# RWKV time mixing, six local-attention transformer layers, and a final norm

A Trainium2 kernel in raw Bass, and a series of changes to it. Each change is traced through the code, then its result is given.

The kernel runs three stages over 2048 tokens in 16 tiles of 128: a time-mixing recurrence, six layers of windowed attention with a gated feed-forward, and a final normalisation. The layer stage is a software pipeline of `step` calls over 96 tile-layers, in which each step projects one tile, attends on earlier ones and runs feed-forward work on tile pairs, with `alive` choosing the parts. The tensor engine fills PSUM banks, the scalar and vector engines evacuate and transform them, Pool builds shifted inputs and rotary tables, and the sync queue loads weights and spreads values. One set of weight buffers such as `w_ffn` serves all layers and is reloaded when counts show that the previous layer's readers have finished. Within a stage, order between engines, and between Pool instructions whose cores could overlap, comes from explicit semaphore counts.

## The inputs

The reference program's inputs, by name, type and shape:

~~~text
L0_attn_x: float32 [1, 2048, 128]
L0_attn_time_maa_x: float32 [128]
L0_attn_time_maa_w: float32 [128]
L0_attn_time_maa_k: float32 [128]
L0_attn_time_maa_v: float32 [128]
L0_attn_time_maa_r: float32 [128]
L0_attn_time_maa_g: float32 [128]
L0_attn_time_maa_w1: float32 [128, 160]
L0_attn_time_maa_w2: float32 [5, 32, 128]
L0_attn_time_decay: float32 [128]
L0_attn_time_decay_w1: float32 [128, 64]
L0_attn_time_decay_w2: float32 [64, 128]
L0_attn_time_faaaa: float32 [2, 64]
L0_attn_Wr: float32 [128, 128]
L0_attn_Wk: float32 [128, 128]
L0_attn_Wv: float32 [128, 128]
L0_attn_Wg: float32 [128, 128]
L0_attn_Wo: float32 [128, 128]
L0_attn_ln_w: float32 [128]
L0_attn_ln_b: float32 [128]
L0_ffn_Wqkv: float32 [6, 128, 3072]
L0_ffn_q_scale: float32 [6, 64]
L0_ffn_k_scale: float32 [6, 64]
L0_ffn_Wo: float32 [6, 1024, 128]
L0_ffn_ln_g: float32 [6, 128]
L0_ffn_ln_b: float32 [6, 128]
L0_ffn_W1: float32 [6, 128, 682]
L0_ffn_b1: float32 [6, 682]
L0_ffn_W2: float32 [6, 341, 128]
L0_ffn_b2: float32 [6, 128]
~~~

## The kernel

This version passes the check below. Parts that the changes do not touch are left out, as marked.

~~~python
from contextlib import ExitStack
import numpy as np
import concourse.bass as bass
from concourse import mybir
F32 = mybir.dt.float32
BF16 = mybir.dt.bfloat16
I32 = mybir.dt.int32
ALU = mybir.AluOpType
ACT = mybir.ActivationFunctionType
AX = mybir.AxisListType
TOKENS, DIM = 2048, 128
TILE = 128
TILES = TOKENS // TILE
HEADS, HEAD = 16, 64
PAIRS = HEADS // 2
INNER = HEADS * HEAD
DEPTH = 6
WINDOW = 32
BLOCKS = TILE // WINDOW
FFN = int(DIM * 4 * 2 / 3)
CHUNKS = [(0, 128), (128, 128), (256, FFN - 256)]
NC_ = len(CHUNKS)
STEPS = DEPTH * TILES
QK_SCALE = 8.0
LN_EPS = 1e-5
GROUP_EPS = 1e-5 * 8 ** 2
R_HEADS, R_HEAD = 2, 64
MIXES, LORA, DECAY_LORA = 5, 32, 64
MASKED = [0, 1, 2, 4, 8, 16]
MASKED_BIT = -1e30
V_MAA_X, V_MAA, V_DECAY, V_BONUS = 0, 1, 6, 7
F_W1, F_G, F_B = 0, 2 * NC_ * 128, 2 * NC_ * 128 + 1
F_W2 = F_G + 16
F_B1A = F_W2 + NC_ * DIM
F_B1G, F_B2 = F_B1A + NC_, F_B1A + 2 * NC_
F_COLS = F_B2 + 1
IN_W2 = 2 * FFN
IN_G = IN_W2 + NC_ * DIM
IN_B1A = IN_G + 2
ROOT_SCALE = 3 / 8
def after(engine, semaphore, count):
    if not isinstance(count, int) or count > 0:
        engine.wait_ge(semaphore, count)
def stand_alone(engine, passed):
    engine.sem_inc(passed, 1)
ROOT_OPS = 9
def inverse_root(dve, ops, x, bound, y, work, magic, done, before):
    for i in ops:
        if i:
            dve.wait_ge(done, before + i)
        if i == 0:
# ... lines 52 to 64 left out
        elif i == 7:
            op = dve.tensor_tensor(work[1], work[0], bound, ALU.mult)
        else:
            op = dve.scalar_tensor_tensor(y, work[1], 1.5, y, ALU.add, ALU.mult)
        op.then_inc(done, 1)
def tile_of(n):
    return n % TILES
def layer_of(n):
    return n // TILES
def columns(n, count=1):
    return bass.ds(tile_of(n) * TILE + 1, TILE * count)
def columns_before(n, count=1):
    return bass.ds(tile_of(n) * TILE, TILE * count)
def build(nc, x, vectors, mix_w1, mix_w2, decay_w1, decay_w2, r_weights, r_norm, wqkv, wo, ffn, qk_scales,
          positions, carry, ident, band, level_masks, out):
    with ExitStack() as ctx:
        def sb(name, shape, dtype=F32):
            return ctx.enter_context(nc.sbuf_tensor(name, shape, dtype))
        def sem(name):
            return ctx.enter_context(nc.semaphore(name))
# ... lines 85 to 95 left out
        w_o = sb("w_o", [128, PAIRS, DIM])
        w_ffn = sb("w_ffn", [128, F_COLS])
        scales = sb("scales", [128, DEPTH, 4, HEAD])
        where = sb("where", [128, TILES, 4, HEAD])
        carry_scale = sb("carry_scale", [128, 1])
        proj_a = ctx.enter_context(nc.psum_tensor("proj_a", [128, 2, 512], F32))
        proj_b = ctx.enter_context(nc.psum_tensor("proj_b", [128, 2, 512], F32))
        att = ctx.enter_context(nc.psum_tensor("att", [128, 2, 512], F32))
        turn = ctx.enter_context(nc.psum_tensor("turn", [128, 2, 512], F32))
        constants_in = sem("constants_in")
        passed = sem("passed")
        constants_made = sem("constants_made")
        x_in = [sem(f"x_in{g}") for g in range(4)]
        tables_in = sem("tables_in")
        q_in, k_in, v_in, wo_in, up_in, down_in = (
            sem(k) for k in ("q_in", "k_in", "v_in", "wo_in", "up_in", "down_in"))
        def load_projection(sp, layer, j):
            part = slice(INNER * j, INNER * j + INNER)
            sp.dma_start(w_qkv[:, part], wqkv[layer, :, part]).then_inc((q_in, k_in, v_in)[j], 16)
        def load_wo(sp, layer):
            sp.dma_start(w_o[:, :, :], wo[layer].rearrange("(p i) o -> i p o", i=128)).then_inc(wo_in, 16)
        def load_up(sp, layer):
            for half in range(2):
                sp.dma_start(w_ffn[:, NC_ * 128 * half:NC_ * 128 * half + FFN],
                             ffn[layer, :, FFN * half:FFN * half + FFN]).then_inc(up_in, 16)
            sp.dma_start(w_ffn[:, F_G:F_G + 2], ffn[layer, :, IN_G:IN_G + 2]).then_inc(up_in, 16)
        def load_down(sp, layer):
            sp.dma_start(w_ffn[:, F_W2:F_W2 + NC_ * DIM], ffn[layer, :, IN_W2:IN_W2 + NC_ * DIM]).then_inc(down_in, 16)
            sp.dma_start(w_ffn[:, F_B1A:F_COLS], ffn[layer, :, IN_B1A:IN_B1A + 2 * NC_ + 1]).then_inc(down_in, 16)
        time_mix(nc, ctx, locals())
        layers(nc, ctx, locals())
        last_norm(nc, ctx, locals())
def time_mix(nc, ctx, given):
    x, vectors, mix_w1, mix_w2, decay_w1, decay_w2, r_weights, r_norm, ident, band, level_masks = (
        given[k] for k in ("x", "vectors", "mix_w1", "mix_w2", "decay_w1", "decay_w2", "r_weights", "r_norm",
                           "ident", "band", "level_masks"))
    xa, xb, x_tok, identity, identity_bf, band_f, band_bf, averager, ones, minus_half = (
        given[k] for k in ("xa", "xb", "x_tok", "identity", "identity_bf", "band_f", "band_bf", "averager",
                           "ones", "minus_half"))
    proj_a, proj_b, att, turn = (given[k] for k in ("proj_a", "proj_b", "att", "turn"))
    constants_in, constants_made, x_in, passed = (
# ... lines 137 to 141 left out
    with ExitStack() as own:
        def sb(name, shape, dtype=F32):
            return own.enter_context(nc.sbuf_tensor(name, shape, dtype))
        def sem(name):
            return ctx.enter_context(nc.semaphore(name))
# ... lines 147 to 211 left out
        LEVELS = 7
        def levels_of(buffer, b):
            return buffer[:, :].rearrange("p (m two b) -> p m two b", two=2, b=b)
        def run(engine, step):
            step(-1, 1, True, False, False)
            step(0, 0, True, True, False)
            with engine.Fori(0, (TILES - 2) // 2) as half:
                step(half * 2 + 1, 1, True, True, True)
                step(half * 2 + 2, 0, True, True, True)
            step(TILES - 1, 1, False, True, True)
            step(TILES, 0, False, False, True)
# ... lines 223 to 228 left out
        with nc.Block() as block:
# ... lines 230 to 254 left out
            def _(pool):
                pool.memset(w2_wide[:, :, :], 0.0).then_inc(zeroed, 1)
                pool.memset(averager[:, :], 1.0 / DIM).then_inc(constants_made, 1)
                pool.memset(ones[:, :], 1.0).then_inc(constants_made, 1)
                pool.memset(minus_half[:, :], -0.5).then_inc(constants_made, 1)
                pool.wait_ge(constants_made, 3)
                with pool.Fori(0, TILES) as c:
                    pool.wait_ge(s_ve, c * 2 + 2)
                    pool.tensor_tensor(rstd[:, :], var_eps[:, :], minus_half[:, 0:R_HEADS], ALU.pow).then_inc(s_pow, 1)
                    pool.wait_ge(s_ve2, c + 1)
                    pool.tensor_tensor(rstd2[:, :], var_eps2[:, :], minus_half[:, 0:1], ALU.pow).then_inc(s_pow2, 1)
            @block.scalar
            def _(act):
# ... lines 268 to 272 left out
                act.wait_ge(weights_in, 16 * 7)
                def step(i, odd, mix_next, weigh, finish):
                    m, p, e = i + 1, 1 - odd, i - 1
                    if mix_next:
# ... lines 277 to 298 left out
                    if mix_next:
                        act.wait_ge(s_lora2, m + 1)
                        after(act, s_decay, m)
                        act.activation(rate[:, :], lora_rate, ACT.Exp, bias=vec[:, V_DECAY:V_DECAY + 1]).then_inc(s_rate, 1)
                        act.wait_ge(s_rate, m + 1)
                        act.activation(decay_one[p][:, :], rate[:, :], ACT.Exp, scale=-1.0).then_inc(s_decay, 1)
                    if finish:
                        act.wait_ge(s_oturn, e + 1)
# ... lines 307 to 309 left out
            def _(dve):
# ... lines 311 to 321 left out
                def scale_level(c, j, odd):
# ... lines 323 to 337 left out
                    dve.tensor_tensor(decay[j][:, :], d_v[:, :, 0], d_v[:, :, 1], ALU.mult).then_inc(s_scaled, 1)
                def step(i, odd, mix_next, weigh, finish):
                    m, p, e = i + 1, 1 - odd, i - 1
                    here = xb[:, bass.ds(m * TILE + 1, TILE)] if mix_next else None
                    def add_levels(blocks):
                        dve.wait_ge(s_cut, i + 1)
                        for q in blocks:
                            part = slice(WINDOW * q, WINDOW * q + WINDOW)
                            dve.tensor_reduce(coef[part, :, part], cut[part, :, :, :].rearrange("p h l t -> p h t l"),
                                              AX.X, ALU.add).then_inc(s_coef, 1)
# ... lines 348 to 387 left out
                    if mix_next:
                        dve.wait_ge(s_mix_up, m + 1)
                        wide = proj_a[:, :, :].rearrange("p a b -> p (a b)")[:, 0:MIXES * TILE].rearrange(
                            "p (s t) -> p s t", s=MIXES)
                        dve.tensor_tensor(share[:, :, :], wide, maa, ALU.add).then_inc(s_add, 1)
                    if weigh:
                        scale_level(i, 4, odd)
# ... lines 395 to 425 left out
                    if finish:
                        dve.wait_ge(s_mom2, e + 1)
                        dve.tensor_scalar(var_eps2[:, :], moments2[:, 1:2], LN_EPS, None, ALU.add).then_inc(s_ve2, 1)
                    if weigh:
                        add_levels((2, 3))
# ... lines 431 to 466 left out
            def _(pe):
# ... lines 468 to 478 left out
                def level(j, r_buffer, odd):
                    for h in range(R_HEADS):
                        rows = slice(R_HEAD * h, R_HEAD * h + R_HEAD)
                        for q in range(BLOCKS):
                            cols = slice(WINDOW * q, WINDOW * q + WINDOW)
                            mm = pe.matmul(att[cols, h, WINDOW * j:WINDOW * j + WINDOW], kf[odd][rows, cols],
                                           r_buffer[rows, cols], start=True, stop=True)
                    mm.then_inc(s_level, 1)
                def near_level(i, j, odd):
                    pe.wait_ge(s_scaled, i * 3 * LEVELS + 3 * (j - 1))
                    stand_alone(pe, passed)
                    level(j, rf[odd], odd)
                def step(i, odd, mix_next, weigh, finish):
                    m, p, e = i + 1, 1 - odd, i - 1
                    if weigh:
# ... lines 494 to 499 left out
                    def mix_up(streams_now):
                        for j in streams_now:
                            if j < 4:
                                pe.matmul(proj_a[:, 0, TILE * j:TILE * j + TILE], w2_wide[:, j, :], mix[:, :],
                                          start=True, stop=True)
                            else:
                                pe.matmul(proj_a[:, 1, 0:TILE], w2_wide[0:LORA, 4, :], mix_last[:, :],
                                          start=True, stop=True).then_inc(s_mix_up, 1)
# ... lines 508 to 589 left out
def layers(nc, ctx, given):
# ... lines 591 to 600 left out
    with ExitStack() as own:
        def sb(name, shape, dtype=F32):
            return own.enter_context(nc.sbuf_tensor(name, shape, dtype))
        def sem(name):
            return ctx.enter_context(nc.semaphore(name))
        TWO = 2 * TILE
# ... lines 607 to 623 left out
        row_max = sb("row_max", [128, HEADS])
        logits = sb("logits", [128, 2, PAIRS, 2 * WINDOW])
        probs = sb("probs", [128, PAIRS, 2, 2 * WINDOW])
        mass = sb("mass", [128, HEADS])
        inv_mass = sb("inv_mass", [128, HEADS])
        p_t = sb("p_t", [128, PAIRS, TILE])
        heads_out = sb("heads_out", [128, PAIRS, 2, HEAD])
        o_t = sb("o_t", [128, PAIRS, TILE])
        shift_f = sb("shift_f", [128, TWO])
        dev = sb("dev", [128, TWO])
        dev_sq = sb("dev_sq", [128, TWO])
        var_f = sb("var_f", [128, 2])
        rstd_f = sb("rstd_f", [128, 2])
        rstd_diag = sb("rstd_diag", [128, 2, TILE])
        norm_n = sb("norm_n", [128, TWO])
        normed = sb("normed", [128, TWO])
        gelu = sb("gelu", [128, NC_, TWO])
        hidden = sb("hidden", [128, NC_, TWO])
        cleared, centre_made = sem("cleared"), sem("centre_made")
        shifted = sem("shifted")
        table_made = sem("table_made")
        q_projected, k_projected, v_projected = sem("q_projected"), sem("k_projected"), sem("v_projected")
        squared = [sem("q_squared"), sem("k_squared")]
        summed = [sem("q_summed"), sem("k_summed")]
        rooted = sem("rooted")
        united = [sem("q_united"), sem("k_united")]
        alonged = [sem("q_alonged"), sem("k_alonged")]
        acrossed = [sem("q_acrossed"), sem("k_acrossed")]
        rotated_in = [sem("q_rotated"), sem("k_rotated")]
        q_turned, q_laid = sem("q_turned"), sem("q_laid")
        k_turned, k_laid, k_carried = sem("k_turned"), sem("k_laid"), sem("k_carried")
        v_laid, v_spread = sem("v_laid"), sem("v_spread")
        scored, maxed, centred, weighed = sem("scored"), sem("maxed"), sem("centred"), sem("weighed")
        massed, mass_inverted = sem("massed"), sem("mass_inverted")
        p_turned, p_laid, mixed, scaled_out = sem("p_turned"), sem("p_laid"), sem("mixed"), sem("scaled_out")
        o_turned, o_laid, attended, xb_ready = sem("o_turned"), sem("o_laid"), sem("attended"), sem("xb_ready")
        f_shifted, dev_made, deviated, dev_squared = (
            sem(k) for k in ("f_shifted", "dev_made", "deviated", "dev_squared"))
        var_made, var_kept, rstd_made, rstd_laid, rstd_spread, scaled_f, normed_f = (
            sem(k) for k in ("var_made", "var_kept", "rstd_made", "rstd_laid", "rstd_spread", "scaled_f", "normed_f"))
        widened, gelued, gated, narrowed, xa_ready = (
            sem(k) for k in ("widened", "gelued", "gated", "narrowed", "xa_ready"))
        XA_BASE = 8
        FIRST, ROUNDS = 7, 44
        def by_head(bank):
            return bank[:, :, :].rearrange("p a (h e) -> p (a h) e", e=HEAD)
        def halves(buffer):
            return buffer[:, :, :].rearrange("p h (two e) -> p h two e", two=2)
        def up_out(i):
            return (bank_b[:, 0, :], bank_b[:, 1, :], bank_t[:, 1, :])[i]
        def alive(s):
            pair = s - 3 - (1 - s % 2)
            return {"p": 0 <= s + 1 < STEPS, "a": 0 <= s < STEPS, "b": 0 <= s - 1 < STEPS, "next": 0 <= s + 2 < STEPS,
                    "norm": s % 2 == 1 and 0 <= pair < STEPS, "up": s % 2 == 0 and 0 <= pair < STEPS,
                    "down": s % 2 == 1 and 0 <= s - 5 < STEPS}
        def run(engine, step):
            for s in range(-1, FIRST):
                step(s, (s - 5) // 2 if s % 2 else (s - 6) // 2, s % 2, alive(s))
            with engine.Fori(0, ROUNDS) as i:
                step(i * 2 + FIRST, i + 1, 1, alive(FIRST + 2))
                step(i * 2 + FIRST + 1, i + 1, 0, alive(FIRST + 3))
            for s in range(FIRST + 2 * ROUNDS, STEPS + 4):
                step(s, (s - 5) // 2 if s % 2 else (s - 6) // 2, s % 2, alive(s))
        with nc.Block() as block:
            @block.sync
            def _(sp):
                def spread(m, odd):
# ... lines 691 to 695 left out
                    for par in range(2):
# ... lines 697 to 699 left out
                        for w in range(BLOCKS):
# ... lines 701 to 703 left out
                            sp.dma_start(v_win[odd][base:base + WINDOW, w, :], before).then_inc(v_spread, 16)
                def load_when(load, semaphore, count, layer, *part):
                    sp.wait_ge(semaphore, count)
                    stand_alone(sp, passed)
                    load(sp, layer, *part)
# ... lines 709 to 711 left out
                with sp.Fori(0, 5) as i:
                    spread(i * 2 + 5, 1)
                    spread(i * 2 + 6, 0)
                with sp.Fori(1, DEPTH) as layer:
                    first = layer * TILES
                    load_when(load_projection, q_projected, first, layer, 0)
                    load_when(load_projection, k_projected, first, layer, 1)
                    load_when(load_projection, v_projected, 2 * first, layer, 2)
                    spread(first - 1, 1)
                    spread(first, 0)
                    load_when(load_wo, attended, first, layer)
                    spread(first + 1, 1)
                    spread(first + 2, 0)
                    load_when(load_up, widened, layer * (NC_ * TILES // 2), layer)
                    spread(first + 3, 1)
                    spread(first + 4, 0)
                    load_when(load_down, xa_ready, layer * (TILES // 2) + XA_BASE, layer)
                    with sp.Fori(0, 5) as i:
                        spread(first + i * 2 + 5, 1)
                        spread(first + i * 2 + 6, 0)
                spread(STEPS - 1, 1)
            @block.gpsimd
            def _(pool):
                pool.wait_ge(tables_in, 48)
                def shift_input(m, odd, pairs_done):
                    after(pool, v_projected, 2 * (m - 1))
                    pool.wait_ge(xa_ready, XA_BASE + pairs_done)
                    pool.tensor_copy(shift_a[odd][0:64, :], xa[0:64, columns(m)]).then_inc(shifted, 1)
                    pool.tensor_copy(shift_a[odd][64:128, :], xa[64:128, columns_before(m)]).then_inc(shifted, 1)
                    pool.wait_ge(shifted, 2 * m + 2)
                def cross(j, p, odd):
                    pool.wait_ge(united[j], p + 1)
                    after(pool, rotated_in[j], p)
                    u, a = halves(unit[j]), halves(across[j])
                    for half in range(2):
                        table = turns[odd][:, 2 * j + 1, 32 * half:32 * half + 32].unsqueeze(1).broadcast_to(
                            [128, HEADS, 32])
                        pool.tensor_tensor(a[:, :, 1 - half, :], u[:, :, half, :], table, ALU.mult)\
                            .then_inc(acrossed[j], 1)
                def add_turned(j, p):
                    pool.wait_ge(alonged[j], p + 1)
                    pool.wait_ge(acrossed[j], 2 * p + 2)
                    after(pool, (q_turned, k_turned)[j], 2 * p)
                    pool.tensor_tensor(rotated[j][:, :, :], along[j][:, :, :], across[j][:, :, :],
                                       ALU.add).then_inc(rotated_in[j], 1)
                shift_input(0, 0, -XA_BASE + 1)
                def step(s, h, odd, live):
                    p, mine = s + 1, 1 - odd
                    if live["p"]:
                        after(pool, alonged[1], p - 1)
                        after(pool, acrossed[1], 2 * (p - 1))
                        after(pool, alonged[0], p - 1)
                        pool.tensor_tensor(turns[mine][:, :, :], where[:, tile_of(p), :, :], scales[:, layer_of(p), :, :],
                                           ALU.mult).then_inc(table_made, 1)
                        pool.wait_ge(table_made, p + 1)
                    if live["norm"]:
                        pool.wait_ge(xb_ready, s - 1)
                        after(pool, dev_made, h + 1)
                        after(pool, rotated_in[1], p if live["p"] else STEPS)
                        after(pool, rstd_made, h + 1)
                        pool.tensor_copy(shift_f[0:64, :], xb[0:64, columns(s - 3, 2)]).then_inc(f_shifted, 1)
                        pool.tensor_copy(shift_f[64:128, :], xb[64:128, columns_before(s - 3, 2)]).then_inc(f_shifted, 1)
                        pool.wait_ge(f_shifted, 2 * (h + 2))
                    if live["next"]:
                        shift_input(s + 2, odd, h - 4 if odd else h - 3)
                    if live["p"]:
                        cross(0, p, mine)
                        pool.tensor_tensor(along[0][:, :, :], unit[0][:, :, :],
                                           turns[mine][:, 0, :].unsqueeze(1).broadcast_to([128, HEADS, HEAD]),
                                           ALU.mult).then_inc(alonged[0], 1)
                        add_turned(0, p)
                        cross(1, p, mine)
                    if live["norm"]:
                        pool.wait_ge(var_kept, h + 2)
                        after(pool, rstd_laid, 2 * (h + 1))
                        pool.tensor_tensor(rstd_f[:, :], var_f[:, :], minus_half[:, 0:2], ALU.pow).then_inc(rstd_made, 1)
                    if live["p"]:
                        add_turned(1, p)
                run(pool, step)
            @block.scalar
            def _(act):
                def step(s, h, odd, live):
                    p, a, b, mine = s + 1, s, s - 1, 1 - odd
                    def square(j):
                        act.wait_ge((q_projected, k_projected)[j], p + 1)
                        after(act, summed[j], p)
                        act.activation(squares[j][:, :, :], by_head((bank_a, bank_b)[j]), ACT.Square)\
                            .then_inc(squared[j], 1)
                    if live["down"]:
                        act.wait_ge(down_in, (layer_of(s - 5) + 1) * 32)
                        for i, (_, size) in enumerate(CHUNKS):
                            act.wait_ge(widened, NC_ * h + i + 1)
                            after(act, gated, NC_ * h)
                            act.activation(gelu[0:size, i, :], up_out(i)[0:size, TWO:], ACT.Gelu,
                                           bias=w_ffn[0:size, F_B1G + i:F_B1G + i + 1]).then_inc(gelued, 1)
                    if live["b"]:
                        for j in range(2):
                            act.wait_ge(p_turned, 2 * b + j + 1)
                            after(act, mixed, 2 * b)
                            act.copy(p_t[:, 4 * j:4 * j + 4, :], bank_s[:, j, :].rearrange("p (a t) -> p a t", t=TILE))\
                                .then_inc(p_laid, 1)
                    if live["up"]:
                        act.wait_ge(rstd_made, h + 2)
                        after(act, rstd_spread, h + 1)
                        for j in range(2):
                            act.activation(rstd_diag[:, j, :], identity[:, :], ACT.Copy, scale=rstd_f[:, j:j + 1])\
                                .then_inc(rstd_laid, 1)
                    if live["p"]:
                        square(0)
                    if live["up"]:
                        act.wait_ge(scaled_f, h + 2)
                        act.wait_ge(up_in, (layer_of(s - 4) + 1) * 48)
                        after(act, widened, NC_ * (h + 1))
                        act.activation(normed[:, :], norm_n[:, :], ACT.Identity, bias=w_ffn[:, F_B:F_B + 1],
                                       scale=w_ffn[:, F_G:F_G + 1]).then_inc(normed_f, 1)
                    if live["p"]:
                        square(1)
                    if live["a"]:
                        for j in range(2):
                            act.wait_ge(q_turned, 2 * a + j + 1)
                            after(act, scored, 2 * a)
                            act.copy(q_t[:, 4 * j:4 * j + 4, :], bank_t[:, j, :].rearrange("p (a t) -> p a t", t=TILE))\
                                .then_inc(q_laid, 1)
                        for j in range(2):
# ... lines 836 to 854 left out
                    if live["a"]:
                        for par in range(2):
                            act.wait_ge(centred, 2 * a + par + 1)
                            after(act, p_turned, 2 * a)
                            after(act, massed, a)
                            act.activation(probs[:, :, par, :], logits[:, par, :, :], ACT.Exp).then_inc(weighed, 1)
                    if live["norm"]:
                        act.wait_ge(dev_made, h + 2)
# ... lines 863 to 868 left out
            def _(dve):
                dve.memset(k_t[:, :, 0:WINDOW], 0.0).then_inc(cleared, 1)
                dve.memset(v_tok[1][TILE - WINDOW:TILE, :, :, :], 0.0).then_inc(cleared, 1)
                dve.sem_inc(xa_ready, XA_BASE)
                dve.memset(magic[:, :, :], float(np.array(0x5F3759DF, np.int32).view(np.float32))).then_inc(centre_made, 1)
                dve.tensor_tensor(centre[:, :], identity[:, :], averager[:, :], ALU.subtract).then_inc(centre_made, 1)
                dve.wait_ge(centre_made, 2)
                dve.wait_ge(cleared, 2)
                dve.wait_ge(tables_in, 48)
                def step(s, h, odd, live):
                    p, a, b, mine = s + 1, s, s - 1, 1 - odd
                    def sum_squares(j):
                        dve.wait_ge(squared[j], p + 1)
                        after(dve, rooted, ROOT_OPS * p)
                        dve.tensor_reduce(sums[:, j, :], squares[j][:, :, :], AX.X, ALU.add).then_inc(summed[j], 1)
                    def divide_out(par):
                        dve.wait_ge(mixed, 2 * b + par + 1)
                        dve.wait_ge(mass_inverted, b + 1)
                        after(dve, o_turned, 2 * b)
                        dve.tensor_tensor(heads_out[:, :, par, :], bank_s[:, par, :].rearrange("p (a e) -> p a e", e=HEAD),
                                          inv_mass[:, :].rearrange("p (a b) -> p a b", b=2)[:, :, par].unsqueeze(2)
                                          .broadcast_to([128, PAIRS, HEAD]), ALU.mult).then_inc(scaled_out, 1)
                    def unite(j):
                        dve.wait_ge(rooted, ROOT_OPS * p + ROOT_OPS)
                        after(dve, alonged[j], p)
                        after(dve, acrossed[j], 2 * p)
                        dve.tensor_tensor(unit[j][:, :, :], by_head((bank_a, bank_b)[j]),
                                          inv_norm[:, j, :].unsqueeze(2).broadcast_to([128, HEADS, HEAD]),
                                          ALU.mult).then_inc(united[j], 1)
                    if live["b"]:
                        dve.wait_ge(weighed, 2 * b + 2)
                        after(dve, mass_inverted, b)
                        dve.tensor_reduce(mass[:, :], probs[:, :, :, :].rearrange("p a b c -> p (a b) c"), AX.X,
                                          ALU.add).then_inc(massed, 1)
                        dve.wait_ge(massed, b + 1)
                        after(dve, scaled_out, 2 * b)
                        dve.reciprocal(inv_mass[:, :], mass[:, :]).then_inc(mass_inverted, 1)
                    if live["down"]:
                        for i, (_, size) in enumerate(CHUNKS):
                            dve.wait_ge(gelued, NC_ * h + i + 1)
                            after(dve, narrowed, h)
                            dve.scalar_tensor_tensor(hidden[0:size, i, :], up_out(i)[0:size, 0:TWO],
# ... lines 911 to 930 left out
                    if live["a"]:
                        for par in range(2):
                            heads = slice(PAIRS * par, PAIRS * par + PAIRS)
                            scores = bank_s[:, par, :].rearrange("p (a c) -> p a c", a=PAIRS)
                            dve.wait_ge(scored, 2 * a + par + 1)
                            dve.tensor_reduce(row_max[:, heads], scores, AX.X, ALU.max).then_inc(maxed, 1)
                            dve.wait_ge(maxed, 2 * a + par + 1)
                            after(dve, weighed, 2 * a)
                            dve.tensor_tensor(logits[:, par, :, :], scores,
                                              row_max[:, heads].unsqueeze(2).broadcast_to([128, PAIRS, 2 * WINDOW]),
                                              ALU.subtract).then_inc(centred, 1)
                    if live["p"]:
                        dve.wait_ge(united[1], p + 1)
                        dve.wait_ge(table_made, p + 1)
                        after(dve, rotated_in[1], p)
                        dve.tensor_tensor(along[1][:, :, :], unit[1][:, :, :],
# ... lines 947 to 963 left out
            def _(pe):
                pe.wait_ge(centre_made, 2)
                mask_first, mask_other = 0, 1
                def transposes(bank, buffer, j, signal):
                    for i in range(4 * j, 4 * j + 4):
                        mm = pe.transpose(bank[:, TILE * (i % 4):TILE * (i % 4) + TILE], buffer[:, TILE * i:TILE * i + TILE],
                                          identity[:, :])
                    mm.then_inc(signal, 1)
# ... lines 972 to 976 left out
                def step(s, h, odd, live):
                    p, a, b, mine = s + 1, s, s - 1, 1 - odd
                    def widen(i):
                        size = CHUNKS[i][1]
                        for half in range(2):
                            col = F_W1 + NC_ * 128 * half + 128 * i
                            mm = pe.matmul(up_out(i)[0:size, TWO * half:TWO * half + TWO], w_ffn[:, col:col + size],
                                           normed[:, :], start=True, stop=True)
                        mm.then_inc(widened, 1)
                    if live["b"]:
                        pe.wait_ge(weighed, 2 * b + 2)
                        for j in range(2):
                            transposes(bank_s[:, j, :], probs_flat, j, p_turned)
                    if live["p"]:
                        pe.wait_ge(shifted, 2 * p + 2)
                        pe.wait_ge(q_in, (layer_of(p) + 1) * 16)
                        after(pe, v_laid, p)
                        stand_alone(pe, passed)
# ... lines 995 to 1001 left out
                    if live["p"]:
                        pe.wait_ge(k_in, (layer_of(p) + 1) * 16)
                        after(pe, united[1], p)
                        if odd:
# ... lines 1006 to 1016 left out
                    if live["a"]:
                        pe.wait_ge(rotated_in[0], a + 1)
                        after(pe, xb_ready, b)
                        stand_alone(pe, passed)
                        transposes(bank_t[:, 0, :], rotated_flat[0], 0, q_turned)
                        if live["down"]:
                            pe.wait_ge(gated, NC_ * (h + 1))
                        transposes(bank_t[:, 1, :], rotated_flat[0], 1, q_turned)
                    if live["b"]:
# ... lines 1026 to 1037 left out
                    if live["a"]:
                        pe.wait_ge(rotated_in[1], a + 1)
                        for j in range(2):
                            pe.wait_ge(q_laid, 2 * a + j + 1)
# ... lines 1042 to 1069 left out
                    if live["p"]:
                        pe.wait_ge(squared[0], p + 1)
                        pe.wait_ge(united[0], p + 1)
                        pe.wait_ge(v_in, (layer_of(p) + 1) * 16)
                        stand_alone(pe, passed)
                        for par in range(2):
                            pe.matmul(bank_a[:, par, :].rearrange("p (a e) -> p a e", a=PAIRS), shift_a[mine][:, :],
                                      values[:, par, :, :], start=True, stop=True).then_inc(v_projected, 1)
                        pe.wait_ge(united[1], p + 1)
                        stand_alone(pe, passed)
                    if live["down"]:
                        pe.wait_ge(gated, NC_ * (h + 1))
                        for i, (_, size) in enumerate(CHUNKS):
                            mm = pe.matmul(bank_b[:, 1, 0:TWO], w_ffn[0:size, F_W2 + DIM * i:F_W2 + DIM * i + DIM],
                                           hidden[0:size, i, :], start=(i == 0), stop=(i == NC_ - 1))
                        mm.then_inc(narrowed, 1)
                    if live["norm"]:
                        pe.wait_ge(f_shifted, 2 * (h + 2))
                        pe.matmul(bank_b[:, 0, 0:TWO], centre[:, :], shift_f[:, :], start=True, stop=True)\
                            .then_inc(dev_made, 1)
# ... lines 1090 to 1097 left out
                    if live["b"]:
                        pe.wait_ge(wo_in, (layer_of(b) + 1) * 16)
                        for a_ in range(PAIRS):
                            if a_ % 4 == 0:
# ... lines 1102 to 1114 left out
def last_norm(nc, ctx, given):
    xa, x_tok, identity, out, att, turn = (given[k] for k in ("xa", "x_tok", "identity", "out", "att", "turn"))
    minus_half = given["minus_half"]
    GROUP = 4
    with ExitStack() as own:
        def sb(name, shape, dtype=F32):
            return own.enter_context(nc.sbuf_tensor(name, shape, dtype))
        def sem(name):
            return ctx.enter_context(nc.semaphore(name))
# ... lines 1124 to 1132 left out
        with nc.Block() as block:
            @block.tensor
            def _(pe):
                for g in range(TILES // GROUP):
                    for j in range(GROUP):
                        t = GROUP * g + j
                        mm = pe.transpose(banks[g][:, DIM * j:DIM * j + DIM], xa[:, 1 + TILE * t:1 + TILE * t + TILE],
                                          identity[:, :])
                    mm.then_inc(l_turned, 1)
            @block.vector
            def _(dve):
                for g in range(TILES // GROUP):
# ... lines 1145 to 1154 left out
                    dve.wait_ge(l_moment, GROUP * g + GROUP)
                    dve.tensor_scalar(var_l[:, tiles], moment[:, tiles, 1], LN_EPS, None, ALU.add).then_inc(l_var, 1)
                for g in range(TILES // GROUP):
                    dve.wait_ge(l_rstd, g + 1)
# ... lines 1159 to 1162 left out
            def _(pool):
                for g in range(TILES // GROUP):
                    tiles = slice(GROUP * g, GROUP * g + GROUP)
                    pool.wait_ge(l_var, g + 1)
                    pool.tensor_tensor(rstd_l[:, tiles], var_l[:, tiles], minus_half[:, 0:GROUP], ALU.pow)\
                        .then_inc(l_rstd, 1)
            @block.sync
            def _(sp):
                for g in range(TILES // GROUP):
                    tiles = slice(GROUP * g, GROUP * g + GROUP)
                    sp.wait_ge(l_final, GROUP * g + GROUP)
                    sp.dma_start(out[0, 512 * g:512 * g + 512, :].rearrange("(t p) c -> p t c", p=TILE),
                                 final[:, tiles, :]).then_inc(stored, 16)
                sp.wait_ge(stored, 16 * (TILES // GROUP))
def position_tables():
    half = np.arange(0, HEAD, 2, dtype=np.float64)
    freq = 1.0 / 10000.0 ** (half / HEAD)
    t = np.arange(TOKENS, dtype=np.float64)
    angle = t[:, None] * freq[None, :]
    base = (half + 0.4 * HEAD) / (1.4 * HEAD)
    power = ((t % TILE) - TILE // 2) / (WINDOW // 2)
    scale = base[None, :] ** power[:, None]
    cos, sin = np.cos(angle), np.sin(angle)
    sign = np.concatenate([np.ones(HEAD // 2), -np.ones(HEAD // 2)])
    both = lambda a: np.concatenate([a, a], -1)
    tables = ROOT_SCALE * np.stack([both(cos * scale) * QK_SCALE, both(sin * scale) * sign * QK_SCALE,
                                    both(cos / scale), both(sin / scale) * sign], 1)
    tables = tables.reshape(TILES, TILE, 4, HEAD).transpose(1, 0, 2, 3)
    carry = np.tile(np.concatenate([base, base]) ** (TILE // (WINDOW // 2)), 2)[:, None]
    return np.ascontiguousarray(tables, np.float32), np.ascontiguousarray(carry, np.float32)
def band_masks():
    a = np.arange(TILE)[:, None]
    c = np.arange(2 * WINDOW)[None, :]
    i = a % WINDOW
    hidden = (c - WINDOW > i) | (i > c)
    first = hidden | ((a < WINDOW) & (c < WINDOW))
    return np.stack([first, hidden], 1).astype(np.float32) * np.float32(MASKED_BIT)
def level_cuts():
    s = (np.arange(128) % WINDOW)[:, None]
    t = np.arange(WINDOW)[None, :]
    cuts = [(s == t) if b == 0 else ((t // b) % 2 == 1) & (s // b == t // b - 1) for b in MASKED]
    return np.stack(cuts, 1).astype(np.float32)
def kernel(**inputs):
    import concourse.bacc as bacc
    from concourse.bass_utils import run_bass_kernel_spmd
    a = {k.removeprefix("L0_"): np.ascontiguousarray(v) for k, v in inputs.items()}
    maa = [a["attn_time_maa_" + k] for k in "xwkvrg"]
    vectors = np.stack(maa + [a["attn_time_decay"], a["attn_time_faaaa"].reshape(-1)], 1)
    r_weights = np.stack([a["attn_W" + k] for k in "rkvgo"])
    r_norm = np.stack([a["attn_ln_w"], a["attn_ln_b"]])
    qk = np.stack([a["ffn_q_scale"], a["ffn_q_scale"], a["ffn_k_scale"], a["ffn_k_scale"]], 1)
    def rows(v, lead):
        wide = np.zeros((DEPTH, NC_ * 128) + v.shape[2:], v.dtype)
        wide[:, :FFN] = v
        return wide.reshape((DEPTH, NC_, 128) + v.shape[2:]).swapaxes(1, 2)
    ffn = np.concatenate([
        a["ffn_W1"],
        rows(a["ffn_W2"], DIM).reshape(DEPTH, 128, NC_ * DIM),
        a["ffn_ln_g"][:, :, None], a["ffn_ln_b"][:, :, None],
        rows(a["ffn_b1"][:, :FFN], 1), rows(a["ffn_b1"][:, FFN:], 1),
        a["ffn_b2"][:, :, None]], 2)
    tables, carry = position_tables()
    arrays = {
        "x": a["attn_x"], "vectors": vectors, "mix_w1": a["attn_time_maa_w1"], "mix_w2": a["attn_time_maa_w2"],
        "decay_w1": a["attn_time_decay_w1"], "decay_w2": a["attn_time_decay_w2"], "r_weights": r_weights,
        "r_norm": r_norm, "wqkv": a["ffn_Wqkv"], "wo": a["ffn_Wo"], "ffn": ffn, "qk_scales": qk,
        "positions": tables, "carry": carry, "ident": np.eye(128, dtype=np.float32), "band": band_masks(),
        "level_masks": level_cuts(),
    }
    arrays = {k + "_dram": np.ascontiguousarray(v) for k, v in arrays.items()}
    nc = bacc.Bacc("TRN2", target_bir_lowering=False, num_devices=1)
    args = [nc.dram_tensor(k, v.shape, mybir.dt.from_np(v.dtype), kind="ExternalInput").ap() for k, v in arrays.items()]
    out = nc.dram_tensor("out_dram", (1, TOKENS, DIM), F32, kind="ExternalOutput").ap()
    build(nc, *args, out)
    result = run_bass_kernel_spmd(nc, [arrays], core_ids=[0])
    return result.results[0]["out_dram"]
~~~

## The check

Each version is built for the chip and then run in the instruction-level simulator with its race detector on. The run must end, and the outputs must be finite and agree with the reference within bounds. A version can fail by a data race (a PSUM bank conflict among them), a semaphore race, a deadlock, NaN or inf, wrong values, a read of memory that it has not written, or a refusal by the build. The simulator fills memory that was never written with NaN and refuses most reads of bytes that still belong to an earlier tile.

## Change 1, to the kernel above

~~~diff
--- before.py
+++ after.py
@@ -34,9 +34,6 @@
 F_B1A = F_W2 + NC_ * DIM
 F_B1G, F_B2 = F_B1A + NC_, F_B1A + 2 * NC_
 F_COLS = F_B2 + 1
-IN_W2 = 2 * FFN
-IN_G = IN_W2 + NC_ * DIM
-IN_B1A = IN_G + 2
 ROOT_SCALE = 3 / 8
 def after(engine, semaphore, count):
     if not isinstance(count, int) or count > 0:
@@ -115,13 +112,9 @@
         def load_wo(sp, layer):
             sp.dma_start(w_o[:, :, :], wo[layer].rearrange("(p i) o -> i p o", i=128)).then_inc(wo_in, 16)
         def load_up(sp, layer):
-            for half in range(2):
-                sp.dma_start(w_ffn[:, NC_ * 128 * half:NC_ * 128 * half + FFN],
-                             ffn[layer, :, FFN * half:FFN * half + FFN]).then_inc(up_in, 16)
-            sp.dma_start(w_ffn[:, F_G:F_G + 2], ffn[layer, :, IN_G:IN_G + 2]).then_inc(up_in, 16)
+            sp.dma_start(w_ffn[:, :F_W2], ffn[layer, :, :F_W2]).then_inc(up_in, 16)
         def load_down(sp, layer):
-            sp.dma_start(w_ffn[:, F_W2:F_W2 + NC_ * DIM], ffn[layer, :, IN_W2:IN_W2 + NC_ * DIM]).then_inc(down_in, 16)
-            sp.dma_start(w_ffn[:, F_B1A:F_COLS], ffn[layer, :, IN_B1A:IN_B1A + 2 * NC_ + 1]).then_inc(down_in, 16)
+            sp.dma_start(w_ffn[:, F_W2:], ffn[layer, :, F_W2:]).then_inc(down_in, 16)
         time_mix(nc, ctx, locals())
         layers(nc, ctx, locals())
         last_norm(nc, ctx, locals())
@@ -738,7 +731,6 @@
                     pool.wait_ge(xa_ready, XA_BASE + pairs_done)
                     pool.tensor_copy(shift_a[odd][0:64, :], xa[0:64, columns(m)]).then_inc(shifted, 1)
                     pool.tensor_copy(shift_a[odd][64:128, :], xa[64:128, columns_before(m)]).then_inc(shifted, 1)
-                    pool.wait_ge(shifted, 2 * m + 2)
                 def cross(j, p, odd):
                     pool.wait_ge(united[j], p + 1)
                     after(pool, rotated_in[j], p)
@@ -763,18 +755,15 @@
                         after(pool, alonged[0], p - 1)
                         pool.tensor_tensor(turns[mine][:, :, :], where[:, tile_of(p), :, :], scales[:, layer_of(p), :, :],
                                            ALU.mult).then_inc(table_made, 1)
-                        pool.wait_ge(table_made, p + 1)
                     if live["norm"]:
                         pool.wait_ge(xb_ready, s - 1)
                         after(pool, dev_made, h + 1)
-                        after(pool, rotated_in[1], p if live["p"] else STEPS)
-                        after(pool, rstd_made, h + 1)
                         pool.tensor_copy(shift_f[0:64, :], xb[0:64, columns(s - 3, 2)]).then_inc(f_shifted, 1)
                         pool.tensor_copy(shift_f[64:128, :], xb[64:128, columns_before(s - 3, 2)]).then_inc(f_shifted, 1)
-                        pool.wait_ge(f_shifted, 2 * (h + 2))
                     if live["next"]:
                         shift_input(s + 2, odd, h - 4 if odd else h - 3)
                     if live["p"]:
+                        pool.wait_ge(table_made, p + 1)
                         cross(0, p, mine)
                         pool.tensor_tensor(along[0][:, :, :], unit[0][:, :, :],
                                            turns[mine][:, 0, :].unsqueeze(1).broadcast_to([128, HEADS, HEAD]),
@@ -798,7 +787,7 @@
                         act.activation(squares[j][:, :, :], by_head((bank_a, bank_b)[j]), ACT.Square)\
                             .then_inc(squared[j], 1)
                     if live["down"]:
-                        act.wait_ge(down_in, (layer_of(s - 5) + 1) * 32)
+                        act.wait_ge(down_in, (layer_of(s - 5) + 1) * 16)
                         for i, (_, size) in enumerate(CHUNKS):
                             act.wait_ge(widened, NC_ * h + i + 1)
                             after(act, gated, NC_ * h)
@@ -820,7 +809,7 @@
                         square(0)
                     if live["up"]:
                         act.wait_ge(scaled_f, h + 2)
-                        act.wait_ge(up_in, (layer_of(s - 4) + 1) * 48)
+                        act.wait_ge(up_in, (layer_of(s - 4) + 1) * 16)
                         after(act, widened, NC_ * (h + 1))
                         act.activation(normed[:, :], norm_n[:, :], ACT.Identity, bias=w_ffn[:, F_B:F_B + 1],
                                        scale=w_ffn[:, F_G:F_G + 1]).then_inc(normed_f, 1)
@@ -1215,10 +1204,14 @@
         wide = np.zeros((DEPTH, NC_ * 128) + v.shape[2:], v.dtype)
         wide[:, :FFN] = v
         return wide.reshape((DEPTH, NC_, 128) + v.shape[2:]).swapaxes(1, 2)
+    def padded(v):
+        wide = np.zeros((DEPTH, DIM, NC_ * 128), v.dtype)
+        wide[:, :, :FFN] = v
+        return wide
     ffn = np.concatenate([
-        a["ffn_W1"],
+        padded(a["ffn_W1"][:, :, :FFN]), padded(a["ffn_W1"][:, :, FFN:]),
+        a["ffn_ln_g"][:, :, None], a["ffn_ln_b"][:, :, None], np.zeros((DEPTH, DIM, 14), np.float32),
         rows(a["ffn_W2"], DIM).reshape(DEPTH, 128, NC_ * DIM),
-        a["ffn_ln_g"][:, :, None], a["ffn_ln_b"][:, :, None],
         rows(a["ffn_b1"][:, :FFN], 1), rows(a["ffn_b1"][:, FFN:], 1),
         a["ffn_b2"][:, :, None]], 2)
     tables, carry = position_tables()
~~~

The change merges the feed-forward weight loads into one DMA each over a padded `ffn` layout, lowers the matching wait counts, drops several Pool waits, and moves the `table_made` wait later. Two things are to be checked: whether the new `ffn` columns and counts match what `w_ffn` readers expect, and whether the remaining waits order every Pool write and increment of `shifted`, `f_shifted` and `rstd_made`.

The new host order puts the two `padded(...)` halves at columns 0 to 767, the norm pair at 768 and 769, then 14 zeros, `ffn_W2` from 784 and seven bias columns from 1168. `F_W1`, `F_G`, `F_B`, `F_W2`, `F_B1A`, `F_B1G` and `F_B2` name the same offsets. Each load is one DMA adding 16 per layer, and both waits ask for 16 per layer, so this place holds.

On Pool, `shift_input(0, 0, -XA_BASE + 1)` now ends with the copy into `shift_a[odd][64:128, :]`. In the step with s = -1, p is 0, so its three `after` calls receive -1, -2 and -1 and emit nothing. The 128-partition multiply into `turns[mine]` follows at once.

The Trainium skill's GPSIMD page states that a Pool instruction does not hold back the next one and that each core moves on after its own sixteen-partition share. The copy starts at row 64 and the multiply at row 0; with shares counted from an instruction's first row, rows 64 to 79 fall to core 0 in the copy and to core 4 in the multiply. No byte is shared, yet two cores can read those partitions together, unordered: a race. The copies of `shift_input(1)` repeat it, but are issued after this pair.

Verdict: it fails with a data race.

Result: the version failed with a data race.

~~~text
RaceCondition: Serialization hazard (Pool instruction with Q7 core 0 reading SBUF partitions 64-79 then Pool instruction with Q7 core 4 reading SBUF partitions 64-79): the earlier instruction is Pool instruction #58 and engine Pool is only synchronized with Pool instructions through #56 when the current instruction issues; two Q7 cores both reading, or both writing, the same 16 SBUF partitions at the same time can corrupt data and hang the Pool engine (seen on trn2 hardware). Make the Pool engine wait for the earlier instruction's completion before it issues the current one.
Earlier instruction:
I-1837 :  PL TensorCopy out=[dt.float32@shift_a0_set+8192:[[128, 64], [1, 128]]] in=[dt.float32@xa_set+131136:[[2049, 64], [1, 128]]]  update:S[shifted]++1
Current instruction:
[cut]
~~~

## Change 2, to the kernel above

~~~diff
--- before.py
+++ after.py
@@ -798,7 +798,7 @@
                         act.activation(squares[j][:, :, :], by_head((bank_a, bank_b)[j]), ACT.Square)\
                             .then_inc(squared[j], 1)
                     if live["down"]:
-                        act.wait_ge(down_in, (layer_of(s - 5) + 1) * 32)
+                        act.wait_ge(down_in, (layer_of(s - 5) + 1) * 16)
                         for i, (_, size) in enumerate(CHUNKS):
                             act.wait_ge(widened, NC_ * h + i + 1)
                             after(act, gated, NC_ * h)
~~~

The change lowers the scalar engine's wait on `down_in` from 32 to 16 per layer, leaving `load_down` as printed. Two things are to be checked: whether the new count implies that both DMAs of the current layer's `load_down` have landed before `w_ffn` is read for `gelu`, and whether the later readers of `w_ffn` for `hidden` and `narrowed` are ordered behind those same DMAs.

`load_down` starts two DMAs per layer, first the `F_W2` block and then the bias columns from `F_B1A` to `F_COLS`, and each adds 16 to `down_in`. When layer L-1 is loaded the semaphore stands at 32L. The changed wait asks for 16(L+1). For layer 1 that is 32, which layer 0's two DMAs supply alone.

Layer 1's load is issued on the sync queue only after `xa_ready` reaches 8 + 8 = 16. The first gelu of layer 1 belongs to s = 21, h = 8. In front of it stand `down_in` at 32, `widened` at 25 and `gated` at 24. `widened` counts matmuls on the columns that `load_up` brings, and `gated` at 24 concerns earlier pairs. The read of `w_ffn[0:size, F_B1G + i:F_B1G + i + 1]` is therefore unordered with layer 1's bias DMA writing that column.

`hidden` waits on `gelued`, and the `narrowed` matmuls wait on `gated`, so both inherit the short count. The matmuls' `F_W2` operand is exposed in the same way, but the gelu comes first in that chain. The version has a data race on `w_ffn`.

Verdict: it fails with a data race.

Result: the version failed with a data race.

~~~text
RaceCondition: Single-core race (core 0)
READ(w_ffn) without proper synchronization with prior op WRITE(w_ffn) that updates down_in to 64, but this READ only waited on down_in >= 32. The prior op is SDMA packets on HWDGE queue of SP (qSPDynamicHW) engines 0,1,2,3,4,5,6,7,8,9,10,11,12,13,14,15 (#372 on engine 0).
Prior Instruction I-1764 :  SP DMACopy out=[dt.float32@w_ffn_set+1168:[[1175, 128], [1, 7]], R64[SP_bcreg0_lo:SP_bcreg0_hi]] in=[dt.float32@ffn_dram_set:R[SP_tmp_1762][[1075, 128], [1, 7]], R64[SP_bcreg0_lo:SP_bcreg0_hi]] queue=qSPDynamicHW mode=Copy oob_is_err=True cce_op=AluOpType.bypass single_packet=False ant_dge_precooked=True  update:S[down_in]+=16
[cut]
~~~

## Change 3, to the kernel above

~~~diff
--- before.py
+++ after.py
@@ -34,9 +34,6 @@
 F_B1A = F_W2 + NC_ * DIM
 F_B1G, F_B2 = F_B1A + NC_, F_B1A + 2 * NC_
 F_COLS = F_B2 + 1
-IN_W2 = 2 * FFN
-IN_G = IN_W2 + NC_ * DIM
-IN_B1A = IN_G + 2
 ROOT_SCALE = 3 / 8
 def after(engine, semaphore, count):
     if not isinstance(count, int) or count > 0:
@@ -115,13 +112,9 @@
         def load_wo(sp, layer):
             sp.dma_start(w_o[:, :, :], wo[layer].rearrange("(p i) o -> i p o", i=128)).then_inc(wo_in, 16)
         def load_up(sp, layer):
-            for half in range(2):
-                sp.dma_start(w_ffn[:, NC_ * 128 * half:NC_ * 128 * half + FFN],
-                             ffn[layer, :, FFN * half:FFN * half + FFN]).then_inc(up_in, 16)
-            sp.dma_start(w_ffn[:, F_G:F_G + 2], ffn[layer, :, IN_G:IN_G + 2]).then_inc(up_in, 16)
+            sp.dma_start(w_ffn[:, :F_W2], ffn[layer, :, :F_W2]).then_inc(up_in, 16)
         def load_down(sp, layer):
-            sp.dma_start(w_ffn[:, F_W2:F_W2 + NC_ * DIM], ffn[layer, :, IN_W2:IN_W2 + NC_ * DIM]).then_inc(down_in, 16)
-            sp.dma_start(w_ffn[:, F_B1A:F_COLS], ffn[layer, :, IN_B1A:IN_B1A + 2 * NC_ + 1]).then_inc(down_in, 16)
+            sp.dma_start(w_ffn[:, F_W2:], ffn[layer, :, F_W2:]).then_inc(down_in, 16)
         time_mix(nc, ctx, locals())
         layers(nc, ctx, locals())
         last_norm(nc, ctx, locals())
@@ -775,6 +768,7 @@
                     if live["next"]:
                         shift_input(s + 2, odd, h - 4 if odd else h - 3)
                     if live["p"]:
+                        pool.wait_ge(table_made, p + 1)
                         cross(0, p, mine)
                         pool.tensor_tensor(along[0][:, :, :], unit[0][:, :, :],
                                            turns[mine][:, 0, :].unsqueeze(1).broadcast_to([128, HEADS, HEAD]),
@@ -798,7 +792,7 @@
                         act.activation(squares[j][:, :, :], by_head((bank_a, bank_b)[j]), ACT.Square)\
                             .then_inc(squared[j], 1)
                     if live["down"]:
-                        act.wait_ge(down_in, (layer_of(s - 5) + 1) * 32)
+                        act.wait_ge(down_in, (layer_of(s - 5) + 1) * 16)
                         for i, (_, size) in enumerate(CHUNKS):
                             act.wait_ge(widened, NC_ * h + i + 1)
                             after(act, gated, NC_ * h)
@@ -820,7 +814,7 @@
                         square(0)
                     if live["up"]:
                         act.wait_ge(scaled_f, h + 2)
-                        act.wait_ge(up_in, (layer_of(s - 4) + 1) * 48)
+                        act.wait_ge(up_in, (layer_of(s - 4) + 1) * 16)
                         after(act, widened, NC_ * (h + 1))
                         act.activation(normed[:, :], norm_n[:, :], ACT.Identity, bias=w_ffn[:, F_B:F_B + 1],
                                        scale=w_ffn[:, F_G:F_G + 1]).then_inc(normed_f, 1)
@@ -1215,10 +1209,14 @@
         wide = np.zeros((DEPTH, NC_ * 128) + v.shape[2:], v.dtype)
         wide[:, :FFN] = v
         return wide.reshape((DEPTH, NC_, 128) + v.shape[2:]).swapaxes(1, 2)
+    def padded(v):
+        wide = np.zeros((DEPTH, DIM, NC_ * 128), v.dtype)
+        wide[:, :, :FFN] = v
+        return wide
     ffn = np.concatenate([
-        a["ffn_W1"],
+        padded(a["ffn_W1"][:, :, :FFN]), padded(a["ffn_W1"][:, :, FFN:]),
+        a["ffn_ln_g"][:, :, None], a["ffn_ln_b"][:, :, None], np.zeros((DEPTH, DIM, 14), np.float32),
         rows(a["ffn_W2"], DIM).reshape(DEPTH, 128, NC_ * DIM),
-        a["ffn_ln_g"][:, :, None], a["ffn_ln_b"][:, :, None],
         rows(a["ffn_b1"][:, :FFN], 1), rows(a["ffn_b1"][:, FFN:], 1),
         a["ffn_b2"][:, :, None]], 2)
     tables, carry = position_tables()
~~~

The change turns `load_up` and `load_down` into one DMA each over a padded `ffn` layout, lowers the `up_in` and `down_in` counts, and adds a second Pool wait on `table_made`. Two things are to be checked: whether each host-side column of `ffn` lands at the `w_ffn` offset its reader uses, and whether each wider DMA overwrites only columns whose previous-layer readers have finished.

The host columns add up as 384 + 384 = 768, which is `F_G`, plus 2 + 14 = 784, which is `F_W2`, plus 384 = 1168, which is `F_B1A`, then 3, 3 and 1 to `F_COLS` = 1175. Both sides of each DMA use the same slice, so every column keeps its index. `widen` stops at 341 and 725, inside the padded halves. One DMA adds 16 per layer, and the waits ask for `(layer_of(s - 4) + 1) * 16` and `(layer_of(s - 5) + 1) * 16`.

`load_up` newly writes 341 to 383, 725 to 767 and 770 to 783, which are padding outside the slices of `widen` and `normed`. Its gate asks for 24 `widened` counts per layer, three chunks for eight pairs, each raised by a chunk's second matmul; the Trainium skill's TensorE page states that matmuls complete in program order. Those matmuls consume `normed`, so the reads of `F_G` and `F_B` are over too.

`load_down` covers the same 391 columns. Its gate counts eight pairs per layer past `XA_BASE`, and `shift_input` reads `xa` behind that semaphore, so gelu, gating and narrowing precede it, as in the kernel before the change. The added `table_made` wait repeats a count that Pool has already seen.

Verdict: it passes the check.

Result: the version passed the check.
